# Interleaving the first trip's transposes with the one-hot lookups, and reworking the order and final layer of the tower

A Trainium2 kernel in raw Bass, reviewed for correctness before it was run.

## The reference

~~~python
import numpy as np
import jax
import jax.numpy as jnp
def _softmax(x, axis=-1):
    return jax.nn.softmax(x, axis=axis)
def _gelu(x):
    return jax.nn.gelu(x, approximate=True)
def _silu(x):
    return jax.nn.silu(x)
def _sigmoid(x):
    return jax.nn.sigmoid(x)
def _layernorm(x, axis=-1, eps=1e-05):
    m = jnp.mean(x, axis=axis, keepdims=True)
    v = jnp.var(x, axis=axis, keepdims=True)
    return (x - m) / jnp.sqrt(v + eps)
def _scatter_add(tgt, idx, src, axis=0):
    return tgt.at[idx].add(src)
def _segment_sum(src, seg, n):
    return jax.ops.segment_sum(src, seg, n)
kernel_name = 'mk_dlrm_tower_d1_rec_r8_9fbd2b'
def setup_inputs(seed: int=0):
    np.random.seed(seed)
    _w = jnp.asarray
    def _rec_inputs():
        import jax
        import jax.numpy as jnp
        _tk = jax.random.key(seed)
        ids = jnp.stack([jax.random.randint(jax.random.fold_in(_tk, 200 + f), (2048,), 0, v, jnp.int32) for f, v in enumerate([1250, 12500, 1000, 12500, 1250, 12500, 125000, 12500, 1250, 1250, 1250, 12500, 1000, 1250, 1250, 12500, 12500, 1000, 1000, 1000, 1000, 12500, 1250, 1250, 1000, 1000])], axis=1)
        tbl_0 = 0.05 * jax.random.normal(jax.random.fold_in(_tk, 500 + 0), (1250, 128), jnp.float32)
        tbl_1 = 0.05 * jax.random.normal(jax.random.fold_in(_tk, 500 + 1), (12500, 128), jnp.float32)
        tbl_2 = 0.05 * jax.random.normal(jax.random.fold_in(_tk, 500 + 2), (1000, 128), jnp.float32)
        tbl_3 = 0.05 * jax.random.normal(jax.random.fold_in(_tk, 500 + 3), (12500, 128), jnp.float32)
        tbl_4 = 0.05 * jax.random.normal(jax.random.fold_in(_tk, 500 + 4), (1250, 128), jnp.float32)
        tbl_5 = 0.05 * jax.random.normal(jax.random.fold_in(_tk, 500 + 5), (12500, 128), jnp.float32)
        tbl_6 = 0.05 * jax.random.normal(jax.random.fold_in(_tk, 500 + 6), (125000, 128), jnp.float32)
        tbl_7 = 0.05 * jax.random.normal(jax.random.fold_in(_tk, 500 + 7), (12500, 128), jnp.float32)
        tbl_8 = 0.05 * jax.random.normal(jax.random.fold_in(_tk, 500 + 8), (1250, 128), jnp.float32)
        tbl_9 = 0.05 * jax.random.normal(jax.random.fold_in(_tk, 500 + 9), (1250, 128), jnp.float32)
        tbl_10 = 0.05 * jax.random.normal(jax.random.fold_in(_tk, 500 + 10), (1250, 128), jnp.float32)
        tbl_11 = 0.05 * jax.random.normal(jax.random.fold_in(_tk, 500 + 11), (12500, 128), jnp.float32)
        tbl_12 = 0.05 * jax.random.normal(jax.random.fold_in(_tk, 500 + 12), (1000, 128), jnp.float32)
        tbl_13 = 0.05 * jax.random.normal(jax.random.fold_in(_tk, 500 + 13), (1250, 128), jnp.float32)
        tbl_14 = 0.05 * jax.random.normal(jax.random.fold_in(_tk, 500 + 14), (1250, 128), jnp.float32)
        tbl_15 = 0.05 * jax.random.normal(jax.random.fold_in(_tk, 500 + 15), (12500, 128), jnp.float32)
        tbl_16 = 0.05 * jax.random.normal(jax.random.fold_in(_tk, 500 + 16), (12500, 128), jnp.float32)
        tbl_17 = 0.05 * jax.random.normal(jax.random.fold_in(_tk, 500 + 17), (1000, 128), jnp.float32)
        tbl_18 = 0.05 * jax.random.normal(jax.random.fold_in(_tk, 500 + 18), (1000, 128), jnp.float32)
        tbl_19 = 0.05 * jax.random.normal(jax.random.fold_in(_tk, 500 + 19), (1000, 128), jnp.float32)
        tbl_20 = 0.05 * jax.random.normal(jax.random.fold_in(_tk, 500 + 20), (1000, 128), jnp.float32)
        tbl_21 = 0.05 * jax.random.normal(jax.random.fold_in(_tk, 500 + 21), (12500, 128), jnp.float32)
        tbl_22 = 0.05 * jax.random.normal(jax.random.fold_in(_tk, 500 + 22), (1250, 128), jnp.float32)
        tbl_23 = 0.05 * jax.random.normal(jax.random.fold_in(_tk, 500 + 23), (1250, 128), jnp.float32)
        tbl_24 = 0.05 * jax.random.normal(jax.random.fold_in(_tk, 500 + 24), (1000, 128), jnp.float32)
        tbl_25 = 0.05 * jax.random.normal(jax.random.fold_in(_tk, 500 + 25), (1000, 128), jnp.float32)
        _rk = jax.random.fold_in(_tk, 7)
        r_dense_features = -0.000520686 + 1.00062 * jax.random.normal(jax.random.fold_in(_rk, 101), (2048, 128), jnp.float32)
        W_top1 = 0.0405887 * jax.random.normal(jax.random.fold_in(_tk, 801), (607, 512), jnp.float32)
        W_top2 = 0.0441942 * jax.random.normal(jax.random.fold_in(_tk, 802), (512, 256), jnp.float32)
        W_top3 = 0.0625 * jax.random.normal(jax.random.fold_in(_tk, 803), (256, 1), jnp.float32)
        b_top1 = jnp.zeros((512,), jnp.float32)
        b_top2 = jnp.zeros((256,), jnp.float32)
        return (r_dense_features, ids, tbl_0, tbl_1, tbl_2, tbl_3, tbl_4, tbl_5, tbl_6, tbl_7, tbl_8, tbl_9, tbl_10, tbl_11, tbl_12, tbl_13, tbl_14, tbl_15, tbl_16, tbl_17, tbl_18, tbl_19, tbl_20, tbl_21, tbl_22, tbl_23, tbl_24, tbl_25, W_top1, b_top1, W_top2, b_top2, W_top3)
    r_dense_features, ids, tbl_0, tbl_1, tbl_2, tbl_3, tbl_4, tbl_5, tbl_6, tbl_7, tbl_8, tbl_9, tbl_10, tbl_11, tbl_12, tbl_13, tbl_14, tbl_15, tbl_16, tbl_17, tbl_18, tbl_19, tbl_20, tbl_21, tbl_22, tbl_23, tbl_24, tbl_25, W_top1, b_top1, W_top2, b_top2, W_top3 = _rec_inputs()
    def _L0_rec_setup():
        import jax, jax.numpy as jnp
        import numpy as np
        B, F, D = (2048, 26, 128)
        key = jax.random.key(seed)
        k1, k2 = jax.random.split(key)
        dense_features = jax.random.normal(k1, (B, D), dtype=jnp.float32)
        sparse_values = jax.random.normal(k2, (B, F, D), dtype=jnp.float32)
        return {'dense_features': dense_features, 'sparse_values': sparse_values}
    _L0_rec_all = _L0_rec_setup()
    _L0_rec_in = {k: v for k, v in _L0_rec_all.items() if k in ()}
    del _L0_rec_all
    return {'r_dense_features': r_dense_features, 'ids': ids, 'tbl_0': tbl_0, 'tbl_1': tbl_1, 'tbl_2': tbl_2, 'tbl_3': tbl_3, 'tbl_4': tbl_4, 'tbl_5': tbl_5, 'tbl_6': tbl_6, 'tbl_7': tbl_7, 'tbl_8': tbl_8, 'tbl_9': tbl_9, 'tbl_10': tbl_10, 'tbl_11': tbl_11, 'tbl_12': tbl_12, 'tbl_13': tbl_13, 'tbl_14': tbl_14, 'tbl_15': tbl_15, 'tbl_16': tbl_16, 'tbl_17': tbl_17, 'tbl_18': tbl_18, 'tbl_19': tbl_19, 'tbl_20': tbl_20, 'tbl_21': tbl_21, 'tbl_22': tbl_22, 'tbl_23': tbl_23, 'tbl_24': tbl_24, 'tbl_25': tbl_25, 'W_top1': W_top1, 'b_top1': b_top1, 'W_top2': W_top2, 'b_top2': b_top2, 'W_top3': W_top3}
def reference(r_dense_features, ids, tbl_0, tbl_1, tbl_2, tbl_3, tbl_4, tbl_5, tbl_6, tbl_7, tbl_8, tbl_9, tbl_10, tbl_11, tbl_12, tbl_13, tbl_14, tbl_15, tbl_16, tbl_17, tbl_18, tbl_19, tbl_20, tbl_21, tbl_22, tbl_23, tbl_24, tbl_25, W_top1, b_top1, W_top2, b_top2, W_top3):
    import jax
    import jax.numpy as jnp
    def _L0_rec_ref(dense_features, sparse_values):
        import jax, jax.numpy as jnp
        import numpy as np
        B, F, D = (2048, 26, 128)
        sd = jnp.einsum('bfd,bd->bf', sparse_values, dense_features)
        ss = jnp.einsum('bfd,bgd->bfg', sparse_values, sparse_values)
        iu, ju = jnp.triu_indices(F, k=1)
        pairs = ss[:, iu, ju]
        return jnp.concatenate([dense_features, sd, pairs], axis=1)
    e = jnp.stack([tbl_0[ids[:, 0]], tbl_1[ids[:, 1]], tbl_2[ids[:, 2]], tbl_3[ids[:, 3]], tbl_4[ids[:, 4]], tbl_5[ids[:, 5]], tbl_6[ids[:, 6]], tbl_7[ids[:, 7]], tbl_8[ids[:, 8]], tbl_9[ids[:, 9]], tbl_10[ids[:, 10]], tbl_11[ids[:, 11]], tbl_12[ids[:, 12]], tbl_13[ids[:, 13]], tbl_14[ids[:, 14]], tbl_15[ids[:, 15]], tbl_16[ids[:, 16]], tbl_17[ids[:, 17]], tbl_18[ids[:, 18]], tbl_19[ids[:, 19]], tbl_20[ids[:, 20]], tbl_21[ids[:, 21]], tbl_22[ids[:, 22]], tbl_23[ids[:, 23]], tbl_24[ids[:, 24]], tbl_25[ids[:, 25]]], axis=1)
    z = _L0_rec_ref(r_dense_features, e)
    z = z.reshape(z.shape[0], -1)
    h = jnp.concatenate([z, r_dense_features], axis=1)
    h = jnp.maximum(h @ W_top1 + b_top1, 0.0)
    h = jnp.maximum(h @ W_top2 + b_top2, 0.0)
    y = h @ W_top3
    return y
_drawn_inputs = setup_inputs
def setup_inputs(seed=0):
    import zlib
    import numpy as np
    out = dict(_drawn_inputs(seed))
    spreads = {'b_top1': (0.0, 0.1), 'b_top2': (0.0, 0.1)}
    factors = {}
    for name, (base, spread) in spreads.items():
        noise = np.random.default_rng([zlib.crc32(name.encode()), seed]).standard_normal(out[name].shape)
        drawn = base * np.exp(spread * noise) if base else spread * noise
        out[name] = jnp.asarray(drawn.astype(out[name].dtype))
    for name, factor in factors.items():
        out[name] = (out[name] * factor).astype(out[name].dtype)
    return out
~~~

## The kernel before

This version passed the check below.

~~~python
from contextlib import ExitStack
import concourse.bass as bass
import numpy as np
from concourse import mybir
ALU = mybir.AluOpType
ACT = mybir.ActivationFunctionType
F32 = mybir.dt.float32
F32R = mybir.dt.float32r
I32 = mybir.dt.int32
B, F, D = 2048, 26, 128
H1, H2 = 512, 256
NF = F + 1
TILE = 128
PAIR = 2 * TILE
NT, NP, NB = B // TILE, B // PAIR, B // (4 * TILE)
ONE_HOT = (2, 12, 17, 18, 19, 20, 24, 25)
GATHERED = tuple(f for f in range(F) if f not in ONE_HOT)
NO, NG = len(ONE_HOT), len(GATHERED)
NX = 1
LOOKED_UP_FIRST = range(NX, NO)
LOADS = tuple(LOOKED_UP_FIRST) + tuple(range(NX))
OH_ROWS = 1000
OH_CHUNKS = 8
OH_K = OH_ROWS // OH_CHUNKS
SET = 4 * TILE
N_IDS = NO // 2
N_STAGED = 4
ORDER = GATHERED + ONE_HOT + (F,)
HALF = NF // 2
NSLOT = HALF + 1
LABEL = [(-s) % NF for s in range(NSLOT)] + [(HALF - s) % NF for s in range(NSLOT - 1)]
QUAD = 32
SPQ = 4
KCH = SPQ
def slot_source(row, slot):
    for over, position in ((False, slot), (True, NSLOT + slot)):
        if position < NF and 1 <= (LABEL[position] - LABEL[row]) % NF <= HALF:
            return position, over
    return None, False
def top1_row(a, b):
    a, b = min(a, b), max(a, b)
    if b == F:
        return D + a
    return D + F + a * F - a * (a + 1) // 2 + (b - a - 1)
def build(nc, gather_ids, one_hot_ids, x_t, tables, w1_pairs, w_top1, b1_cols, w_top2, b2_cols, w3_cols,
          row_numbers, over_mask, identity, out):
    with ExitStack() as ctx:
        def sb(name, shape, dt, stack=ctx):
            return stack.enter_context(nc.sbuf_tensor(name, shape, dt))
        def sem(name):
            return ctx.enter_context(nc.semaphore(name))
        index_all = sb("index_all", [128, NT, NG + NX], I32)
        index_now = sb("index_now", [128, 4, NG + NX], I32)
        gathered = sb("gathered", [128, 4, NG + NX, D], F32)
        fixed = sb("fixed", [128, NO, SET], F32)
        dense_t = sb("dense_t", [128, B], F32)
        high = [sb(f"high{k}", [OH_K, OH_CHUNKS, D], F32R) for k in range(NO)]
        low = [sb(f"low{k}", [OH_K, OH_CHUNKS, D], F32R) for k in range(NO)]
        ids_row = sb("ids_row", [128, N_IDS, SET], I32)
        onehot = [sb(f"onehot{i}", [OH_K, SET], F32R) for i in range(4)]
        embed = [sb(f"embed{i}", [128, TILE, NF], F32) for i in range(2)]
        w1p = sb("w1p", [128, KCH, H1], F32)
        w1d = sb("w1d", [128, H1], F32)
        w2 = sb("w2", [128, H1 // 128, H2], F32)
        w3 = sb("w3", [128, H2 // 128], F32)
        b1 = sb("b1", [128, H1 // 128], F32)
        b2 = sb("b2", [128, H2 // 128], F32)
        row_no = sb("row_no", [128, OH_CHUNKS], F32)
        mask = sb("mask", [128, NSLOT - 1], I32)
        ident = sb("ident", [128, 128], F32)
        with ExitStack() as preparation:
            table = [sb(f"table{i}", [OH_K, OH_CHUNKS, D], F32, preparation) for i in range(N_STAGED)]
            w1d_last = sb("w1d_last", [128, H1], F32, preparation)
        slots = sb("slots", [128, NSLOT, 64], F32)
        zpairs = [sb(f"zpairs{i}", [128, KCH, PAIR], F32) for i in range(2)]
        h1 = sb("h1", [128, H1 // 128, PAIR], F32)
        h2 = sb("h2", [128, H2 // 128, PAIR], F32)
        turned = [ctx.enter_context(nc.psum_tensor(f"turned{i}", [128, 4, 128], F32)) for i in range(2)]
        gram = [ctx.enter_context(nc.psum_tensor(f"gram{i}", [128, 512], F32)) for i in range(2)]
        acc = ctx.enter_context(nc.psum_tensor("acc", [128, 4, 512], F32))
        index_loaded = sem("index_loaded")
        row_numbers_loaded = sem("row_numbers_loaded")
        consts_loaded = sem("consts_loaded")
        weights_loaded = sem("weights_loaded")
        dense_loaded = sem("dense_loaded")
        first_ids_loaded = [sem(f"first_ids_loaded{i}") for i in range(N_IDS)]
        ids_loaded = sem("ids_loaded")
        late_ids_loaded = [sem(f"late_ids_loaded{i}") for i in range(N_IDS)]
        table_loaded = [sem(f"table_loaded{i}") for i in range(N_STAGED)]
        high_ready = sem("high_ready")
        low_ready = sem("low_ready")
        onehot_ready = sem("onehot_ready")
        onehot_used = sem("onehot_used")
        lookup_ready = sem("lookup_ready")
        lookup_kept = sem("lookup_kept")
        index_ready = sem("index_ready")
        rows_landed = [sem(f"rows_landed{i}") for i in range(4)]
        turned_ready = [sem(f"turned_ready{i}") for i in range(2)]
        turned_kept = [sem(f"turned_kept{i}") for i in range(2)]
        fixed_placed = sem("fixed_placed")
        gram_ready = sem("gram_ready")
        slots_copied = sem("slots_copied")
        slots_ready = sem("slots_ready")
        w1d_summed = sem("w1d_summed")
        moved_act = sem("moved_act")
        moved_dve = sem("moved_dve")
        act_in = sem("act_in")
        act_out = sem("act_out")
        dve_in = sem("dve_in")
        dve_out = sem("dve_out")
        y_stored = sem("y_stored")
        N_CONSTS, N_WEIGHTS = 2, 7
        block = ctx.enter_context(nc.Block())
        def gathered_in(t):
            return NG + NX if isinstance(t, int) and t == 0 else NG
        def group_of(t, g):
            return range(4 * g, min(4 * g + 4, gathered_in(t)))
        NGR = -(-NG // 4)
        assert NGR % 2 == 1 and NG + NX <= 4 * NGR
        def rows_landed_by(t):
            return 16 * (NG * (t + 1) + NX)
        def groups_before(t, m, g, parity):
            return (2 * NGR) * t + (NGR * m + g + (1 - parity)) // 2
        USED = OH_CHUNKS - 1
        def lookups_before(t, k):
            return NO * t + k - NX
        MOVED_BY_ACT = (3, 2)
        def due(value):
            return not isinstance(value, int) or value > 0
        @block.sync
        def _(sp):
            sp.dma_start(index_all[:], gather_ids.rearrange("(n p) g -> p n g", p=128)).then_inc(index_loaded, 16)
            sp.dma_start(row_no[:], row_numbers).then_inc(row_numbers_loaded, 16)
            for n, k in enumerate(LOADS):
                if n < N_IDS:
                    sp.dma_start(ids_row[:, k % N_IDS, :], one_hot_ids[:, k, 0:SET].to_broadcast([128, SET])
                                 ).then_inc(first_ids_loaded[k % N_IDS], 16)
                if n >= N_STAGED:
                    sp.wait_ge(low_ready, n - N_STAGED + 1)
                sp.dma_start(table[n % N_STAGED][:], tables[ONE_HOT[k]].rearrange("(p c) d -> p c d", c=OH_CHUNKS)
                             ).then_inc(table_loaded[n % N_STAGED], 16)
                if n == NO - NX - 1:
                    sp.dma_start(ident[:], identity).then_inc(consts_loaded, 16)
                    sp.dma_start(mask[:], over_mask).then_inc(consts_loaded, 16)
                    sp.dma_start(dense_t[:], x_t).then_inc(dense_loaded, 16)
            sp.dma_start(w1d[:], w_top1[0:D, :]).then_inc(weights_loaded, 16)
            sp.dma_start(w1d_last[:], w_top1[w_top1.shape[0] - D:w_top1.shape[0], :]).then_inc(weights_loaded, 16)
            sp.dma_start(b1[:], b1_cols).then_inc(weights_loaded, 16)
            sp.dma_start(w1p[:], w1_pairs.rearrange("c p h -> p c h")).then_inc(weights_loaded, 16)
            sp.dma_start(w2[:], w_top2.rearrange("(k p) h -> p k h", p=128)).then_inc(weights_loaded, 16)
            sp.dma_start(b2[:], b2_cols).then_inc(weights_loaded, 16)
            sp.dma_start(w3[:], w3_cols).then_inc(weights_loaded, 16)
            sp.wait_ge(act_out, 4 * NP)
            sp.dma_start(out, dense_t[0:1, :]).then_inc(y_stored, 16)
            sp.wait_ge(y_stored, 16)
        @block.gpsimd
        def _(pool):
            pool.wait_ge(index_loaded, 16)
            def copy_index(t, m):
                nc.gpsimd.tensor_copy(index_now[:, m, :], index_all[:, 4 * t + m, :]).then_inc(index_ready, 1)
            def gather(t, m, last=False):
                pool.wait_ge(index_ready, 4 * t + m + 1)
                end = (NGR * m + NGR - 1) % 2
                if due(groups_before(t - 1, m, NGR, end)):
                    pool.wait_ge(turned_ready[end], groups_before(t - 1, m, NGR, end))
                tn, mn = (t, m + 1) if m < 3 else (t + 1, 0)
                if due(tn):
                    pool.wait_ge(rows_landed[mn], rows_landed_by(tn - 1))
                if not last:
                    copy_index(tn, mn)
                for g, f in enumerate((GATHERED + ONE_HOT)[:gathered_in(t)]):
                    nc.gpsimd.indirect_dma_start(
                        gathered[:, m, g, :], None, tables[f],
                        bass.IndirectOffsetOnAxis(ap=index_now[:, m, g:g + 1], axis=0),
                    ).then_inc(rows_landed[m], 16)
            copy_index(0, 0)
            for m in range(4):
                gather(0, m)
            with pool.Fori(1, NB - 1) as t:
                for m in range(4):
                    gather(t, m)
            for m in range(4):
                gather(NB - 1, m, last=(m == 3))
        @block.tensor
        def _(pe):
            def look_up(t, k):
                q = lookups_before(t, k)
                if due(q - 1):
                    pe.wait_ge(lookup_kept, q - 1)
                if isinstance(t, int) and (t == 0 or t == 1 and k < NX):
                    pe.wait_ge(high_ready, LOADS.index(k) + 1)
                    pe.wait_ge(low_ready, LOADS.index(k) + 1)
                for c in range(OH_CHUNKS):
                    pe.wait_ge(onehot_ready, OH_CHUNKS * q + c + 1)
                    nc.tensor.matmul(acc[:, k % 2, :], high[k][:, c, :], onehot[c % 4][:],
                                     start=(c == 0), stop=False)
                    nc.tensor.matmul(acc[:, k % 2, :], low[k][:, c, :], onehot[c % 4][:],
                                     start=False, stop=(c == USED)
                                     ).then_inc(onehot_used if c < USED else lookup_ready, 1)
            def transpose_rows(t, m, groups=range(NGR)):
                for g in groups:
                    if g == 0:
                        pe.wait_ge(rows_landed[m], rows_landed_by(t))
                    parity = (NGR * m + g) % 2
                    if due(groups_before(t, m, g, parity)):
                        pe.wait_ge(turned_kept[parity], groups_before(t, m, g, parity))
                    for n, r in enumerate(group_of(t, g)):
                        mm = nc.tensor.transpose(turned[parity][:, n, :], gathered[:, m, r, :], ident[:])
                    mm.then_inc(turned_ready[parity], 1)
            def gram_half(t, m, b, turning=None):
                if b == 0:
                    pe.wait_ge(fixed_placed, 4 * t + m + 1)
                    pe.wait_ge(turned_kept[0], groups_before(t, m, NGR, 0))
                    pe.wait_ge(turned_kept[1], groups_before(t, m, NGR, 1))
                if due(8 * t + 2 * m + b - 1):
                    pe.wait_ge(slots_ready, 8 * t + 2 * m + b - 1)
                for i in range(16):
                    if turning and i % 2 == 0 and i // 2 - 1 in range(NGR):
                        transpose_rows(*turning, groups=[i // 2 - 1])
                    for j in range(4):
                        rows = embed[m % 2][:, 32 * j + 16 * b + i, :]
                        mm = nc.tensor.matmul(gram[b][QUAD * j:QUAD * j + NF, NF * i:NF * (i + 1)],
                                              rows, rows, start=True, stop=True)
                mm.then_inc(gram_ready, 1)
            def tower(t, a, last=False):
                u = 2 * t + a
                dense = dense_t[:, bass.ds(PAIR * u, PAIR)].rearrange("p (n j i) -> p j n i", n=2, j=4)
                for c in range(4):
                    if c == 0 and a == 0 and not last:
                        pe.wait_ge(lookup_kept, lookups_before(t + 2, 0))
                    if c == 2:
                        pe.wait_ge(act_out, 4 * u + 1)
                    if c == 3:
                        pe.wait_ge(dve_out, 3 * u + 1)
                    cols = slice(128 * c, 128 * (c + 1))
                    nc.tensor.matmul(acc[:, c % 2, 0:PAIR], w1d[:, cols], dense, start=True, stop=False)
                    if c == 0:
                        pe.wait_ge(moved_act, u + 1)
                        pe.wait_ge(moved_dve, u + 1)
                    for s in range(KCH):
                        k = QUAD * sum(SPQ * q + s < NSLOT for q in range(4))
                        mm = nc.tensor.matmul(acc[:, c % 2, 0:PAIR], w1p[0:k, s, cols], zpairs[a][0:k, s, :],
                                              start=False, stop=(s == KCH - 1))
                    mm.then_inc(act_in if c % 2 == 0 else dve_in, 1)
                for c in range(4):
                    if c % 2 == 0:
                        pe.wait_ge(act_out, 4 * u + 1 + c // 2)
                    else:
                        pe.wait_ge(dve_out, 3 * u + 1 + c // 2)
                    for o in range(2):
                        mm = nc.tensor.matmul(acc[:, 2 + o, 0:PAIR], w2[:, c, 128 * o:128 * (o + 1)], h1[:, c, :],
                                              start=(c == 0), stop=(c == 3))
                        if c == 3:
                            mm.then_inc(act_in if o == 0 else dve_in, 1)
                pe.wait_ge(act_out, 4 * u + 3)
                nc.tensor.matmul(acc[0:1, 2, 0:PAIR], w3[:, 0:1], h2[:, 0, :], start=True, stop=False)
                pe.wait_ge(dve_out, 3 * u + 3)
                nc.tensor.matmul(acc[0:1, 2, 0:PAIR], w3[:, 1:2], h2[:, 1, :], start=False, stop=True
                                 ).then_inc(act_in, 1)
            def four_tiles(t, first=False, last=False):
                gram_half(t, 0, 0)
                if first:
                    gram_half(t, 0, 1)
                    for k in range(NX):
                        look_up(t + 1, k)
                    transpose_rows(t, 1)
                else:
                    if not last:
                        tower(t - 1, 1)
                    gram_half(t, 0, 1, turning=(t, 1))
                gram_half(t, 1, 0)
                gram_half(t, 1, 1, turning=None if first else (t, 2))
                if last:
                    tower(t - 1, 1)
                else:
                    for k in range(NX if first else 0, NO):
                        look_up(t + 1, k)
                        if first and k == NO // 2:
                            transpose_rows(t, 2)
                gram_half(t, 2, 0)
                gram_half(t, 2, 1, turning=(t, 3))
                if first:
                    pe.wait_ge(weights_loaded, 16 * N_WEIGHTS)
                    pe.wait_ge(w1d_summed, 1)
                if not last:
                    tower(t, 0)
                gram_half(t, 3, 0)
                gram_half(t, 3, 1, turning=None if last else (t + 1, 0))
                if last:
                    tower(t, 0, last)
                    tower(t, 1)
            for k in LOOKED_UP_FIRST:
                if k == NO - 1:
                    pe.wait_ge(consts_loaded, 16 * N_CONSTS)
                    transpose_rows(0, 0)
                look_up(0, k)
            four_tiles(0, first=True)
            with pe.Fori(1, NB - 1) as t:
                four_tiles(t)
            four_tiles(NB - 1, last=True)
        @block.scalar
        def _(act):
            def split_high(n):
                act.wait_ge(table_loaded[n % N_STAGED], 16 * (n // N_STAGED + 1))
                nc.scalar.copy(high[LOADS[n]][:], table[n % N_STAGED][:]).then_inc(high_ready, 1)
            def keep_lookup(t, k):
                act.wait_ge(lookup_ready, lookups_before(t, k) + 1)
                nc.scalar.copy(fixed[:, k, :], acc[:, k % 2, :]).then_inc(lookup_kept, 1)
                if k + N_IDS < NO:
                    act.dma_start(ids_row[:, k, :],
                                  one_hot_ids[:, k + N_IDS, bass.ds(SET * t, SET)].to_broadcast([128, SET])
                                  ).then_inc(late_ids_loaded[k], 16)
            def load_ids(t):
                act.dma_start(ids_row[:],
                              one_hot_ids[:, 0:N_IDS, bass.ds(SET * t, SET)].to_broadcast([128, N_IDS, SET])
                              ).then_inc(ids_loaded, 16)
            def keep_turned(t, m):
                if due(8 * t + 2 * m - 2):
                    act.wait_ge(gram_ready, 8 * t + 2 * m - 2)
                for g in range(NGR):
                    group = group_of(t, g)
                    if (NGR * m + g) % 2 == 0:
                        act.wait_ge(turned_ready[0], groups_before(t, m, g, 0) + 1)
                        nc.scalar.copy(embed[m % 2][:, :, group[0]:group[-1] + 1].rearrange("p n f -> p f n"),
                                       turned[0][:, 0:len(group), :]).then_inc(turned_kept[0], 1)
            def place_fixed(t, m):
                if due(8 * t + 2 * m - 2):
                    act.wait_ge(gram_ready, 8 * t + 2 * m - 2)
                r = gathered_in(t)
                nc.scalar.copy(embed[m % 2][:, :, r:F].rearrange("p n f -> p f n"),
                               fixed[:, r - NG:NO, TILE * m:TILE * (m + 1)])
                nc.scalar.copy(embed[m % 2][:, :, F], dense_t[:, bass.ds(TILE * (4 * t + m), TILE)]
                               ).then_inc(fixed_placed, 1)
            def copy_slots(t, m, b):
                if m % 2 == 0 and b == 0 and due(2 * t + m // 2):
                    act.wait_ge(moved_act, 2 * t + m // 2)
                    act.wait_ge(moved_dve, 2 * t + m // 2)
                act.wait_ge(gram_ready, 8 * t + 2 * m + b + 1)
                i0 = 32 * (m % 2) + 16 * b
                nc.scalar.copy(slots[:, 0:NSLOT - 1, i0:i0 + 16],
                               gram[b][:, 0:16 * NF].rearrange("p (i f) -> p f i", f=NF)[:, 0:NSLOT - 1, :]
                               ).then_inc(slots_copied, 1)
            def move_slots(t, a):
                act.wait_ge(slots_ready, 8 * t + 4 * (a + 1))
                for j in range(MOVED_BY_ACT[a]):
                    for q in range(4):
                        n = min(SPQ, NSLOT - SPQ * q)
                        ins = nc.scalar.copy(zpairs[a][QUAD * q:QUAD * (q + 1), 0:n, 64 * j:64 * (j + 1)],
                                             slots[QUAD * j:QUAD * (j + 1), SPQ * q:SPQ * q + n, :])
                ins.then_inc(moved_act, 1)
            def tower(t, a):
                u = 2 * t + a
                for n, c in enumerate((0, 2)):
                    act.wait_ge(act_in, 4 * u + n + 1)
                    nc.scalar.activation(h1[:, c, :], acc[:, 0, 0:PAIR], ACT.Relu, bias=b1[:, c:c + 1]
                                         ).then_inc(act_out, 1)
                act.wait_ge(act_in, 4 * u + 3)
                nc.scalar.activation(h2[:, 0, :], acc[:, 2, 0:PAIR], ACT.Relu, bias=b2[:, 0:1]).then_inc(act_out, 1)
                act.wait_ge(act_in, 4 * u + 4)
                for n in range(2):
                    ins = nc.scalar.copy(dense_t[0:1, bass.ds(PAIR * u + TILE * n, TILE)].rearrange("p (j i) -> p j i", j=4),
                                         acc[0:1, 2, 0:PAIR].rearrange("p (j n i) -> p n j i", n=2, j=4)[:, n])
                ins.then_inc(act_out, 1)
            def four_tiles(t, first=False, last=False):
                if not last and not first:
                    load_ids(t + 1)
                copy_slots(t, 0, 0)
                place_fixed(t, 1)
                if first:
                    copy_slots(t, 0, 1)
                    for k in range(NX):
                        keep_lookup(t + 1, k)
                    keep_turned(t, 1)
                else:
                    if not last:
                        tower(t - 1, 1)
                    keep_turned(t, 1)
                    copy_slots(t, 0, 1)
                copy_slots(t, 1, 0)
                place_fixed(t, 2)
                if not first:
                    keep_turned(t, 2)
                copy_slots(t, 1, 1)
                place_fixed(t, 3)
                if not last:
                    act.wait_ge(fixed_placed, 4 * t + 4)
                    for k in range(NX if first else 0, NO):
                        keep_lookup(t + 1, k)
                        if k == (NX if first else 0):
                            move_slots(t, 0)
                        if first and k == NO // 2:
                            keep_turned(t, 2)
                else:
                    move_slots(t, 0)
                    tower(t - 1, 1)
                copy_slots(t, 2, 0)
                keep_turned(t, 3)
                copy_slots(t, 2, 1)
                if not last:
                    tower(t, 0)
                copy_slots(t, 3, 0)
                if not last:
                    act.wait_ge(lookup_kept, lookups_before(t + 2, 0))
                    place_fixed(t + 1, 0)
                    keep_turned(t + 1, 0)
                copy_slots(t, 3, 1)
                move_slots(t, 1)
                if last:
                    tower(t, 0)
                    tower(t, 1)
            split_high(0)
            split_high(1)
            for n, k in enumerate(LOOKED_UP_FIRST):
                if n + 2 < NO:
                    split_high(n + 2)
                if k == NO - 1:
                    keep_turned(0, 0)
                keep_lookup(0, k)
            load_ids(1)
            act.wait_ge(dense_loaded, 16)
            act.wait_ge(lookup_kept, NO - NX)
            place_fixed(0, 0)
            act.wait_ge(weights_loaded, 16 * N_WEIGHTS)
            four_tiles(0, first=True)
            with act.Fori(1, NB - 1) as t:
                four_tiles(t)
            four_tiles(NB - 1, last=True)
        @block.vector
        def _(dve):
            for b in range(2):
                nc.vector.memset(gram[b][:], 0.0)
            def split_low(n):
                k = LOADS[n]
                dve.wait_ge(table_loaded[n % N_STAGED], 16 * (n // N_STAGED + 1))
                dve.wait_ge(high_ready, n + 1)
                nc.vector.tensor_tensor(low[k][:], table[n % N_STAGED][:], high[k][:].bitcast(F32), ALU.subtract
                                        ).then_inc(low_ready, 1)
            def one_hots(t, k, chunks=range(OH_CHUNKS)):
                q = lookups_before(t, k)
                for c in chunks:
                    if c == 0:
                        if isinstance(t, int) and t == 0 and LOADS.index(k) < N_IDS:
                            dve.wait_ge(first_ids_loaded[k % N_IDS], 16)
                        elif k < N_IDS:
                            dve.wait_ge(ids_loaded, 16 * t)
                        else:
                            dve.wait_ge(late_ids_loaded[k % N_IDS], 16 * (t + (k >= NX + N_IDS)))
                    if c >= 4:
                        dve.wait_ge(onehot_used, USED * q + c - 3)
                    elif due(q):
                        if c == 3:
                            dve.wait_ge(lookup_ready, q)
                        else:
                            dve.wait_ge(onehot_used, USED * (q - 1) + c + 5)
                    nc.vector.tensor_scalar(onehot[c % 4][:], ids_row[0:OH_K, k % N_IDS, :],
                                            row_no[0:OH_K, c:c + 1], None, ALU.is_equal
                                            ).then_inc(onehot_ready, 1)
            def keep_turned(t, m):
                if due(8 * t + 2 * m - 2):
                    dve.wait_ge(gram_ready, 8 * t + 2 * m - 2)
                for g in range(NGR):
                    group = group_of(t, g)
                    if (NGR * m + g) % 2 == 1:
                        dve.wait_ge(turned_ready[1], groups_before(t, m, g, 1) + 1)
                        nc.vector.tensor_copy(embed[m % 2][:, :, group[0]:group[-1] + 1].rearrange("p n f -> p f n"),
                                              turned[1][:, 0:len(group), :]).then_inc(turned_kept[1], 1)
            def lay_over(t, m, b):
                dve.wait_ge(slots_copied, 8 * t + 2 * m + b + 1)
                i0 = 32 * (m % 2) + 16 * b
                columns = gram[b][:, 0:16 * NF].rearrange("p (i f) -> p f i", f=NF)
                nc.vector.tensor_copy(slots[:, NSLOT - 1, i0:i0 + 16], columns[:, NSLOT - 1, :])
                nc.vector.copy_predicated(
                    slots[:, 0:NSLOT - 1, i0:i0 + 16],
                    mask[:].unsqueeze(2).to_broadcast([128, NSLOT - 1, 16]), columns[:, NSLOT:NF, :]
                ).then_inc(slots_ready, 1)
            def move_slots(t, a):
                dve.wait_ge(slots_ready, 8 * t + 4 * (a + 1))
                for j in range(MOVED_BY_ACT[a], 4):
                    for q in range(4):
                        n = min(SPQ, NSLOT - SPQ * q)
                        ins = nc.vector.tensor_copy(zpairs[a][QUAD * q:QUAD * (q + 1), 0:n, 64 * j:64 * (j + 1)],
                                                    slots[QUAD * j:QUAD * (j + 1), SPQ * q:SPQ * q + n, :])
                ins.then_inc(moved_dve, 1)
            def tower(t, a):
                u = 2 * t + a
                for n, c in enumerate((1, 3)):
                    dve.wait_ge(dve_in, 3 * u + n + 1)
                    nc.vector.tensor_scalar(h1[:, c, :], acc[:, 1, 0:PAIR], b1[:, c:c + 1], 0.0, ALU.add, ALU.max
                                            ).then_inc(dve_out, 1)
                dve.wait_ge(dve_in, 3 * u + 3)
                nc.vector.tensor_scalar(h2[:, 1, :], acc[:, 3, 0:PAIR], b2[:, 1:2], 0.0, ALU.add, ALU.max
                                        ).then_inc(dve_out, 1)
            def four_tiles(t, first=False, last=False):
                lay_over(t, 0, 0)
                if first:
                    one_hots(t + 1, 0, range(4))
                    lay_over(t, 0, 1)
                    one_hots(t + 1, 0, range(4, OH_CHUNKS))
                    for k in range(1, NX):
                        one_hots(t + 1, k)
                    keep_turned(t, 1)
                else:
                    if not last:
                        tower(t - 1, 1)
                    keep_turned(t, 1)
                    lay_over(t, 0, 1)
                lay_over(t, 1, 0)
                if not first:
                    keep_turned(t, 2)
                k0 = NX if first else 0
                if not last:
                    one_hots(t + 1, k0, range(4))
                lay_over(t, 1, 1)
                if not last:
                    one_hots(t + 1, k0, range(4, OH_CHUNKS))
                move_slots(t, 0)
                if not last:
                    for k in range(k0 + 1, NO):
                        one_hots(t + 1, k)
                        if first and k == NO // 2:
                            keep_turned(t, 2)
                else:
                    tower(t - 1, 1)
                lay_over(t, 2, 0)
                keep_turned(t, 3)
                lay_over(t, 2, 1)
                if not last:
                    tower(t, 0)
                lay_over(t, 3, 0)
                if not last:
                    keep_turned(t + 1, 0)
                lay_over(t, 3, 1)
                move_slots(t, 1)
                if last:
                    tower(t, 0)
                    tower(t, 1)
            dve.wait_ge(row_numbers_loaded, 16)
            one_hots(0, NX, range(4))
            split_low(0)
            one_hots(0, NX, range(4, OH_CHUNKS))
            for n, k in enumerate(LOOKED_UP_FIRST[1:], 1):
                split_low(n)
                if k == NO - 1:
                    keep_turned(0, 0)
                one_hots(0, k)
            for n in range(NO - NX, NO):
                split_low(n)
            dve.wait_ge(consts_loaded, 16 * N_CONSTS)
            dve.wait_ge(weights_loaded, 16 * N_WEIGHTS)
            nc.vector.tensor_tensor(w1d[:], w1d[:], w1d_last[:], ALU.add).then_inc(w1d_summed, 1)
            four_tiles(0, first=True)
            with dve.Fori(1, NB - 1) as t:
                four_tiles(t)
            four_tiles(NB - 1, last=True)
def kernel(**inputs):
    import concourse.bacc as _bacc
    from concourse.bass_utils import run_bass_kernel_spmd as _run
    a = {k: np.ascontiguousarray(v) for k, v in inputs.items()}
    w = a["W_top1"]
    w1_pairs = np.zeros((KCH, 128, H1), w.dtype)
    over_mask = np.zeros((128, NSLOT - 1), np.int32)
    for slot in range(NSLOT):
        for row in range(NF):
            position, over = slot_source(row, slot)
            if position is None:
                continue
            w1_pairs[slot % SPQ, QUAD * (slot // SPQ) + row] = w[top1_row(ORDER[row], ORDER[position])]
            if over:
                over_mask[row::QUAD, slot] = 1
    arrays = {
        "gather_ids": np.ascontiguousarray(a["ids"][:, GATHERED + ONE_HOT[:NX]]),
        "one_hot_ids": np.ascontiguousarray(a["ids"][:, ONE_HOT].T)[None],
        "x_t": np.ascontiguousarray(a["r_dense_features"].T),
        "w1_pairs": w1_pairs,
        "w_top1": w,
        "b1_cols": np.ascontiguousarray(a["b_top1"].reshape(-1, 128).T),
        "w_top2": a["W_top2"],
        "b2_cols": np.ascontiguousarray(a["b_top2"].reshape(-1, 128).T),
        "w3_cols": np.ascontiguousarray(a["W_top3"].reshape(-1, 128).T),
        "row_numbers": np.arange(128 * OH_CHUNKS, dtype=np.float32).reshape(128, OH_CHUNKS),
        "over_mask": over_mask,
        "identity": np.eye(128, dtype=np.float32),
    }
    tables = {f"tbl_{f}": a[f"tbl_{f}"] for f in range(F)}
    nc = _bacc.Bacc("TRN2", target_bir_lowering=False, num_devices=1)
    def dram(name, array):
        return nc.dram_tensor(f"in_{name}", array.shape, mybir.dt.from_np(array.dtype), kind="ExternalInput").ap()
    args = {name: dram(name, array) for name, array in arrays.items()}
    args["tables"] = [dram(name, array) for name, array in tables.items()]
    args["out"] = nc.dram_tensor("out", (1, B), F32, kind="ExternalOutput").ap()
    build(nc, **args)
    r = _run(nc, [{f"in_{name}": array for name, array in (arrays | tables).items()}], core_ids=[0])
    return r.results[0]["out"].reshape(B, 1)
~~~

## The change

The change keeps the tensor engine fed during the first group of tiles by placing the five transpose groups of a tile between the chunks of a one-hot lookup, instead of before or after it. Scalar and vector engines evacuate the turned rows alongside that lookup. In the tower, the dense matmul for the second column block is issued before the wait on the moved slots, and the final 256-to-1 layer is split over four column tiles so that its matmuls can overlap. The last trip also lets the scalar engine run the pending tower before it moves slots and places fixed columns.

~~~diff
--- before.py
+++ after.py
@@ -182,16 +182,18 @@
             for m in range(4):
                 gather(NB - 1, m, last=(m == 3))
         @block.tensor
         def _(pe):
-            def look_up(t, k):
+            def look_up(t, k, turning=None):
                 q = lookups_before(t, k)
                 if due(q - 1):
                     pe.wait_ge(lookup_kept, q - 1)
                 if isinstance(t, int) and (t == 0 or t == 1 and k < NX):
                     pe.wait_ge(high_ready, LOADS.index(k) + 1)
                     pe.wait_ge(low_ready, LOADS.index(k) + 1)
                 for c in range(OH_CHUNKS):
+                    if turning and c - 1 in range(NGR):
+                        transpose_rows(*turning, groups=[c - 1])
                     pe.wait_ge(onehot_ready, OH_CHUNKS * q + c + 1)
                     nc.tensor.matmul(acc[:, k % 2, :], high[k][:, c, :], onehot[c % 4][:],
                                      start=(c == 0), stop=False)
                     nc.tensor.matmul(acc[:, k % 2, :], low[k][:, c, :], onehot[c % 4][:],
@@ -232,10 +234,12 @@
                         pe.wait_ge(act_out, 4 * u + 1)
                     if c == 3:
                         pe.wait_ge(dve_out, 3 * u + 1)
                     cols = slice(128 * c, 128 * (c + 1))
-                    nc.tensor.matmul(acc[:, c % 2, 0:PAIR], w1d[:, cols], dense, start=True, stop=False)
+                    if c != 1:
+                        nc.tensor.matmul(acc[:, c % 2, 0:PAIR], w1d[:, cols], dense, start=True, stop=False)
                     if c == 0:
+                        nc.tensor.matmul(acc[:, 1, 0:PAIR], w1d[:, 128:256], dense, start=True, stop=False)
                         pe.wait_ge(moved_act, u + 1)
                         pe.wait_ge(moved_dve, u + 1)
                     for s in range(KCH):
                         k = QUAD * sum(SPQ * q + s < NSLOT for q in range(4))
@@ -251,20 +255,23 @@
                         mm = nc.tensor.matmul(acc[:, 2 + o, 0:PAIR], w2[:, c, 128 * o:128 * (o + 1)], h1[:, c, :],
                                               start=(c == 0), stop=(c == 3))
                         if c == 3:
                             mm.then_inc(act_in if o == 0 else dve_in, 1)
-                pe.wait_ge(act_out, 4 * u + 3)
-                nc.tensor.matmul(acc[0:1, 2, 0:PAIR], w3[:, 0:1], h2[:, 0, :], start=True, stop=False)
-                pe.wait_ge(dve_out, 3 * u + 3)
-                nc.tensor.matmul(acc[0:1, 2, 0:PAIR], w3[:, 1:2], h2[:, 1, :], start=False, stop=True
-                                 ).then_inc(act_in, 1)
+                for c in range(2):
+                    if c == 0:
+                        pe.wait_ge(act_out, 4 * u + 3)
+                    else:
+                        pe.wait_ge(dve_out, 3 * u + 3)
+                    for j in range(4):
+                        mm = nc.tensor.matmul(acc[QUAD * j:QUAD * j + 1, 2, 64 * j:64 * (j + 1)], w3[:, c:c + 1],
+                                              h2[:, c, 64 * j:64 * (j + 1)], start=(c == 0), stop=(c == 1))
+                mm.then_inc(act_in, 1)
             def four_tiles(t, first=False, last=False):
                 gram_half(t, 0, 0)
                 if first:
                     gram_half(t, 0, 1)
                     for k in range(NX):
-                        look_up(t + 1, k)
-                    transpose_rows(t, 1)
+                        look_up(t + 1, k, turning=(t, 1) if k == NX - 1 else None)
                 else:
                     if not last:
                         tower(t - 1, 1)
                     gram_half(t, 0, 1, turning=(t, 1))
@@ -273,11 +280,9 @@
                 if last:
                     tower(t - 1, 1)
                 else:
                     for k in range(NX if first else 0, NO):
-                        look_up(t + 1, k)
-                        if first and k == NO // 2:
-                            transpose_rows(t, 2)
+                        look_up(t + 1, k, turning=(t, 2) if first and k == NO // 2 else None)
                 gram_half(t, 2, 0)
                 gram_half(t, 2, 1, turning=(t, 3))
                 if first:
                     pe.wait_ge(weights_loaded, 16 * N_WEIGHTS)
@@ -291,10 +296,9 @@
                     tower(t, 1)
             for k in LOOKED_UP_FIRST:
                 if k == NO - 1:
                     pe.wait_ge(consts_loaded, 16 * N_CONSTS)
-                    transpose_rows(0, 0)
-                look_up(0, k)
+                look_up(0, k, turning=(0, 0) if k == NO - 1 else None)
             four_tiles(0, first=True)
             with pe.Fori(1, NB - 1) as t:
                 four_tiles(t)
             four_tiles(NB - 1, last=True)
@@ -356,11 +360,12 @@
                                          ).then_inc(act_out, 1)
                 act.wait_ge(act_in, 4 * u + 3)
                 nc.scalar.activation(h2[:, 0, :], acc[:, 2, 0:PAIR], ACT.Relu, bias=b2[:, 0:1]).then_inc(act_out, 1)
                 act.wait_ge(act_in, 4 * u + 4)
-                for n in range(2):
-                    ins = nc.scalar.copy(dense_t[0:1, bass.ds(PAIR * u + TILE * n, TILE)].rearrange("p (j i) -> p j i", j=4),
-                                         acc[0:1, 2, 0:PAIR].rearrange("p (j n i) -> p n j i", n=2, j=4)[:, n])
+                y = dense_t[0:1, bass.ds(PAIR * u, PAIR)].rearrange("p (n j i) -> p j n i", n=2, j=4)
+                for j in range(4):
+                    ins = nc.scalar.copy(y[:, j], acc[QUAD * j:QUAD * j + 1, 2, 64 * j:64 * (j + 1)].rearrange(
+                        "p (n i) -> p n i", n=2))
                 ins.then_inc(act_out, 1)
             def four_tiles(t, first=False, last=False):
                 if not last and not first:
                     load_ids(t + 1)
@@ -368,10 +373,11 @@
                 place_fixed(t, 1)
                 if first:
                     copy_slots(t, 0, 1)
                     for k in range(NX):
+                        if k == NX - 1:
+                            keep_turned(t, 1)
                         keep_lookup(t + 1, k)
-                    keep_turned(t, 1)
                 else:
                     if not last:
                         tower(t - 1, 1)
                     keep_turned(t, 1)
@@ -380,20 +386,21 @@
                 place_fixed(t, 2)
                 if not first:
                     keep_turned(t, 2)
                 copy_slots(t, 1, 1)
-                place_fixed(t, 3)
-                if not last:
+                if not last:
+                    place_fixed(t, 3)
                     act.wait_ge(fixed_placed, 4 * t + 4)
                     for k in range(NX if first else 0, NO):
+                        if first and k == NO // 2:
+                            keep_turned(t, 2)
                         keep_lookup(t + 1, k)
                         if k == (NX if first else 0):
                             move_slots(t, 0)
-                        if first and k == NO // 2:
-                            keep_turned(t, 2)
                 else:
+                    tower(t - 1, 1)
                     move_slots(t, 0)
-                    tower(t - 1, 1)
+                    place_fixed(t, 3)
                 copy_slots(t, 2, 0)
                 keep_turned(t, 3)
                 copy_slots(t, 2, 1)
                 if not last:
@@ -434,11 +441,13 @@
                 dve.wait_ge(table_loaded[n % N_STAGED], 16 * (n // N_STAGED + 1))
                 dve.wait_ge(high_ready, n + 1)
                 nc.vector.tensor_tensor(low[k][:], table[n % N_STAGED][:], high[k][:].bitcast(F32), ALU.subtract
                                         ).then_inc(low_ready, 1)
-            def one_hots(t, k, chunks=range(OH_CHUNKS)):
+            def one_hots(t, k, chunks=range(OH_CHUNKS), turning=None):
                 q = lookups_before(t, k)
                 for c in chunks:
+                    if turning and c - 3 in range(NGR):
+                        keep_turned(*turning, groups=[c - 3])
                     if c == 0:
                         if isinstance(t, int) and t == 0 and LOADS.index(k) < N_IDS:
                             dve.wait_ge(first_ids_loaded[k % N_IDS], 16)
                         elif k < N_IDS:
@@ -454,12 +463,12 @@
                             dve.wait_ge(onehot_used, USED * (q - 1) + c + 5)
                     nc.vector.tensor_scalar(onehot[c % 4][:], ids_row[0:OH_K, k % N_IDS, :],
                                             row_no[0:OH_K, c:c + 1], None, ALU.is_equal
                                             ).then_inc(onehot_ready, 1)
-            def keep_turned(t, m):
-                if due(8 * t + 2 * m - 2):
+            def keep_turned(t, m, groups=range(NGR)):
+                if 0 in groups and due(8 * t + 2 * m - 2):
                     dve.wait_ge(gram_ready, 8 * t + 2 * m - 2)
-                for g in range(NGR):
+                for g in groups:
                     group = group_of(t, g)
                     if (NGR * m + g) % 2 == 1:
                         dve.wait_ge(turned_ready[1], groups_before(t, m, g, 1) + 1)
                         nc.vector.tensor_copy(embed[m % 2][:, :, group[0]:group[-1] + 1].rearrange("p n f -> p f n"),
@@ -515,11 +524,9 @@
                     one_hots(t + 1, k0, range(4, OH_CHUNKS))
                 move_slots(t, 0)
                 if not last:
                     for k in range(k0 + 1, NO):
-                        one_hots(t + 1, k)
-                        if first and k == NO // 2:
-                            keep_turned(t, 2)
+                        one_hots(t + 1, k, turning=(t, 2) if first and k == NO // 2 else None)
                 else:
                     tower(t - 1, 1)
                 lay_over(t, 2, 0)
                 keep_turned(t, 3)
@@ -539,11 +546,9 @@
             split_low(0)
             one_hots(0, NX, range(4, OH_CHUNKS))
             for n, k in enumerate(LOOKED_UP_FIRST[1:], 1):
                 split_low(n)
-                if k == NO - 1:
-                    keep_turned(0, 0)
-                one_hots(0, k)
+                one_hots(0, k, turning=(0, 0) if k == NO - 1 else None)
             for n in range(NO - NX, NO):
                 split_low(n)
             dve.wait_ge(consts_loaded, 16 * N_CONSTS)
             dve.wait_ge(weights_loaded, 16 * N_WEIGHTS)
~~~

## The check

The check is the build for the chip, then a run in the instruction-level simulator with its race detector on. The run must end, and the outputs must be finite and agree with the reference within bounds. The ways it can end:

A. it passes
B. a data race: two accesses to the same memory (SBUF, PSUM or DRAM) that nothing orders, a PSUM bank conflict among them
C. a semaphore race: a wait that different increments can meet, or an increment or clear that is not ordered with a wait and can change what the wait sees
D. deadlock or hang: instructions wait on each other for ever, whether the build finds the cycle, the simulator stops, or the run times out
E. NaN or inf turns up in an output or on the way
F. wrong values: finite, but they differ from the reference by more than the check allows
G. a read of memory that was never written or still holds another tile's data, or an access out of bounds
H. the build refuses the kernel: no space, an operand or instruction that the hardware rules do not allow, or a check of the builder such as low-precision accumulation
I. the chip stops the program with an error

## The review, before the run

The riskiest area is the three places where `transpose_rows` now runs inside `look_up`. The tensor engine can stop mid-lookup on `turned_kept`, and the vector engine both raises `turned_kept[1]` and feeds the lookup through `onehot_ready`. Each place has to be traced on both engines.

**Prologue, `look_up(0, 7, turning=(0, 0))`.** Parity 1 holds groups 1 and 3.
- PE transposes group 1 before chunk 2 and group 3 before chunk 4. Group 3 needs `turned_kept[1] >= 1`.
- DVE runs `one_hots(0, k, turning=(0, 0) ...)`, so it keeps group 1 before chunk 4 and group 3 before chunk 6.
- ACT calls `keep_turned(0, 0)` before `keep_lookup(0, 7)` and covers groups 0, 2 and 4.

Every wait is met.

**Tile 2, `k == NO // 2`, `turning=(0, 2)`.** The parities are the same as in tile 0. DVE passes `turning` and ACT moved `keep_turned(t, 2)` ahead of `keep_lookup`. This is sound.

**Tile 1, `look_up(t + 1, k, turning=(t, 1) if k == NX - 1 else None)`, that is `look_up(1, 0)`.** Here `NGR * m` is 5, so groups 0, 2 and 4 have parity 1 and belong to DVE. After tile 0, `turned_kept[1]` is 2 and `turned_kept[0]` is 3.
- PE, c = 1: group 0 needs `turned_kept[1] >= 2`, which holds.
- PE, c = 2: group 1 needs `turned_kept[0] >= 3`, which holds.
- PE, c = 3: group 2 needs `groups_before(0, 1, 2, 1)` = 7 // 2 = 3. The third increment comes only from DVE keeping group 0 of this tile. PE waits for it before chunk 3's matmuls.

DVE's `first` branch was not given the interleaving. It still runs `one_hots(t + 1, 0, range(4))`, `lay_over(t, 0, 1)`, `one_hots(t + 1, 0, range(4, OH_CHUNKS))`, and only then `keep_turned(t, 1)`.

With q = 7, chunk 7 waits on `dve.wait_ge(onehot_used, USED * q + c - 3)` = 53. Seven earlier lookups gave 49, and chunks 0 to 2 of this one give 52. The 53rd comes from chunk 3's second matmul, which sits behind PE's wait.

So PE waits for `turned_kept[1]` = 3, DVE waits for `onehot_used` = 53, and each holds what the other needs. ACT moved its `keep_turned(t, 1)` before `keep_lookup`. It keeps group 1 and then waits for group 3, so it cannot break the cycle. In the old order the whole lookup ended before `transpose_rows(t, 1)`, so this cycle did not exist.

**Tower, early dense matmul into bank 1.** For a = 0, except in the last trip's `tower(t, 0, last)`, `lookup_kept` at `lookups_before(t + 2, 0)` frees both banks. For a = 1, the previous tower already waited for `dve_out` 3u+2. Banks 0 and 1 have separate zero regions, so two open groups are safe.

**Final layer.** Each j writes one row in its own quadrant of bank 2, after `act_out` 4u+3. As the Trainium skill's PSUM page says, a starting matmul clears bits per bank and quadrant, so the four groups do not disturb each other. `act_in` still rises four times per u, and `act_out` also four times.

**Output layout.** Column 64j + 32n + i goes to `(n j i)` through `y[:, j]`, matching `dense`. The write to `dense_t[0:1]` follows every read of those columns.

**Last trip on ACT.** `place_fixed(t, 3)` after `tower(t - 1, 1)` still precedes the PE wait on `fixed_placed` 4t+4, and touches other columns of `dense_t`. Safe.

**Numerics and shapes.** The sums have the same terms, and no new dtype or allocation appears.

The place that deserves least trust is `look_up(1, 0)` against DVE's unchanged `first` branch. The cycle is reached on the first trip whatever the timing.

Chances: A 2%, B 1%, C 1%, D 93%, E 0.5%, F 1%, G 0.5%, H 1%, I 0%.

Forecast: D

## The result

The version deadlocked.

~~~text
DeadlockException: Deadlock detected!
simulate(): machine quiescent with 48 timeline(s) still parked — deadlock:
  core 0 I-1224: parked on DeviceAcquire { device: Engine { engine: PE, component: WAIT_STAGE }, role: OTHER, parts: DeviceParts { mask: 65535, mode: 0 } }
  core 0 I-1224: parked on SemWait { wait: SyncWait { sync_type: semaphore, id: 132, ant_name: Some("turned_kept1"), wait_mode: sem_ge_imm, wait_value: Some(3), wait_reg: None }, receive_overhead_ns: 29 }
  core 0 I-1225: parked on DeviceAcquire { device: Engine { engine: PE, component: WAIT_STAGE }, role: OTHER, parts: DeviceParts { mask: 65535, mode: 0 } }
  core 0 I-1226: parked on DeviceAcquire { device: Engine { engine: PE, component: WAIT_STAGE }, role: OTHER, parts: DeviceParts { mask: 65535, mode: 0 } }
  core 0 I-1227: parked on DeviceAcquire { device: Engine { engine: PE, component: WAIT_STAGE }, role: OTHER, parts: DeviceParts { mask: 65535, mode: 0 } }
  core 0 I-1229: parked on DeviceAcquire { device: Engine { engine: PE, component: WAIT_STAGE }, role: OTHER, parts: DeviceParts { mask: 65535, mode: 0 } }
  core 0 I-1230: parked on DeviceAcquire { device: Engine { engine: PE, component: WAIT_STAGE }, role: OTHER, parts: DeviceParts { mask: 65535, mode: 0 } }
  core 0 I-1232: parked on DeviceAcquire { device: Engine { engine: PE, component: WAIT_STAGE }, role: OTHER, parts: DeviceParts { mask: 65535, mode: 0 } }
  core 0 I-1233: parked on DeviceAcquire { device: Engine { engine: PE, component: WAIT_STAGE }, role: OTHER, parts: DeviceParts { mask: 65535, mode: 0 } }
  core 0 I-1247: parked on Dev
~~~

## The repair

A later version passed the same check. Against the failing version:

~~~diff
--- before.py
+++ after.py
@@ -445,8 +445,8 @@
             def one_hots(t, k, chunks=range(OH_CHUNKS), turning=None):
                 q = lookups_before(t, k)
                 for c in chunks:
-                    if turning and c - 3 in range(NGR):
-                        keep_turned(*turning, groups=[c - 3])
+                    if turning and c >= 4:
+                        keep_turned(*turning, groups=[c - 4] if c < USED else range(c - 4, NGR))
                     if c == 0:
                         if isinstance(t, int) and t == 0 and LOADS.index(k) < N_IDS:
                             dve.wait_ge(first_ids_loaded[k % N_IDS], 16)
@@ -504,10 +504,9 @@
                 if first:
                     one_hots(t + 1, 0, range(4))
                     lay_over(t, 0, 1)
-                    one_hots(t + 1, 0, range(4, OH_CHUNKS))
+                    one_hots(t + 1, 0, range(4, OH_CHUNKS), turning=(t, 1) if NX == 1 else None)
                     for k in range(1, NX):
-                        one_hots(t + 1, k)
-                    keep_turned(t, 1)
+                        one_hots(t + 1, k, turning=(t, 1) if k == NX - 1 else None)
                 else:
                     if not last:
                         tower(t - 1, 1)
~~~

## Which parts matter

Each of these was run through the same check:

- only the part of the repair at lines 448 to 449 (from `if turning and c - 3 in range(NGR):`) of the failing version: deadlocked, as before
- only the part of the repair at lines 507 to 510 (from `one_hots(t + 1, 0, range(4, OH_CHUNKS))`) of the failing version: deadlocked, as before

## Why

The fault is an interleaving that, for tile 1, was applied to the tensor and scalar engines but not to the vector engine. In the tensor engine's `first` branch the changed line is `look_up(t + 1, k, turning=(t, 1) if k == NX - 1 else None)`. With NX = 1 this is `look_up(1, 0)`, carrying the transposes of tile 1 of the first trip. The vector engine's `first` branch is unchanged.

**Code order on the tensor engine (PE).** In `look_up(1, 0)`, transpose group c - 1 comes just before chunk c. Group 0 precedes chunk 1, group 1 precedes chunk 2, and group 2 precedes chunk 3. Chunk 3's second matmul comes after group 2 and increments `onehot_used`.

**Code order on the vector engine (DVE).** First come `one_hots(t + 1, 0, range(4))` and `lay_over(t, 0, 1)`. Then come chunks 4 to 7, and only after them `keep_turned(t, 1)`, which increments `turned_kept[1]`.

**Counts.** For tile 1, `NGR * m` is 5, so groups 0, 2 and 4 have parity 1 and belong to DVE.
- Tile 0 left `turned_kept[1]` at 2, from groups 1 and 3.
- PE's group 2 waits for `groups_before(0, 1, 2, 1)` = 7 // 2 = 3. Only DVE's keep of group 0 supplies the third increment.
- DVE's chunk 7 has q = 7 and waits for `onehot_used` >= 7 * 7 + 7 - 3 = 53.
- Seven earlier lookups gave 49, and chunks 0 to 2 of this one make 52. The 53rd is chunk 3's matmul.

So PE waits at group 2 for a keep that stands after DVE's chunk 7. DVE waits at chunk 7 for a matmul that stands after PE's group 2.

The tool shows PE's half: I-1224 is parked on `turned_kept1` with `wait_value: Some(3)`. By the counts above, tile 1's group 2 is the only place where PE waits for that value. The message is cut off before any entry that names DVE, so the 53 comes from the code alone. The scalar engine keeps group 1, then waits for group 3, which PE never reaches. It is held up but is not part of the cycle.

**The repair.** Both hunks are needed, and the runs of the parts decide this: each alone deadlocked.

The hunk at lines 507 to 510 passes `turning=(t, 1)` to the call for chunks 4 to 7 and drops the late `keep_turned(t, 1)`. Alone it still uses `c - 3`, which puts group 0 at c = 3, and that chunk is outside `range(4, OH_CHUNKS)`. Group 0 is never kept. At c = 5 DVE turns to group 2 and waits for `turned_ready[1]` >= 4. PE has raised it to 3 and still waits for `turned_kept[1]` = 3.

The hunk at lines 448 to 449 moves group 0 to c = 4 and keeps groups 3 and 4 together at c = 7. Alone it changes nothing for tile 1, because no call passes that tile as `turning`.

With both hunks, DVE keeps group 0 before chunk 4, which raises `turned_kept[1]` to 3. PE passes group 2, and DVE keeps it before chunk 6, giving 4. PE then transposes group 4 before chunk 5, and DVE keeps it before chunk 7. Each keep waits for a transpose that PE reaches before it needs the one-hot of the chunk that follows the keep. The cycle is removed, not hidden.

The `turning` added inside `for k in range(1, NX)` does nothing here, because with NX = 1 that loop is empty. Tiles 0 and 2 also move to the later schedule. By the counts they were already free of a cycle; no run isolates them. The tower changes were left as they were in the passing version.

Putting tile 1's `transpose_rows` back after its lookup should also work, with the scalar engine's `keep_turned(t, 1)` put back after `keep_lookup` (not run).

## On a chip

A chip would hang too. The waits are in the program and neither can be met, and the TensorE page of the Trainium skill says matmuls start and complete in program order, so chunk 3's matmul cannot pass the waiting group. The skill's "Debugging Trainium Hangs" names an unsatisfiable set of semaphore waits as a cause of a hang; no chip run is shown.

## The review in hindsight

The review named the fault and chose the right letter. The deciding step was to check all three new interleavings on every engine and to notice that "DVE's `first` branch was not given the interleaving". It then put numbers on both sides: `turned_kept[1]` = 3 on PE and `onehot_used` = 53 on DVE. The tool's message confirms the first number exactly.

It also traced tiles 0 and 2 with the same rules and found them sound. That isolated `look_up(1, 0)` as the one bad place.

One small slip lies elsewhere: "the previous tower already waited for `dve_out` 3u+2" uses the current u. The previous tower's wait is 3(u - 1) + 2, and the conclusion stands.

## What to carry to other kernels

When work is interleaved into a loop on one engine, find every other engine that releases or feeds that work and check that its code order was interleaved at the same place. Write each wait as a number and name the instruction that supplies the last increment; if that instruction stands behind a wait that only a later instruction of the first engine can meet, there is a cycle. When a helper maps chunk numbers to side work, check each caller's chunk range too: here a call starting at chunk 4 skipped the group mapped to chunk 3, and that half of the repair alone still deadlocked.
